# A change to a kernel

A Trainium2 kernel in raw Bass. Each change is traced through the code before it is run; then its result is given, and at the end why.

## The inputs

From the reference program:

~~~python
kernel_name = 'mk_conv_preact_d4_conv_nchw1024_r4_d78267'
~~~

The reference program's inputs, by name, type and shape:

~~~text
x: float32 [8, 256, 32, 32]
L0_conv_in_proj_w: float32 [768, 256]
L0_conv_in_proj_b: float32 [768]
L0_conv_dw_w: float32 [256, 1, 3]
L0_conv_dw_b: float32 [256]
L0_conv_dbc_w: float32 [34, 256]
L0_conv_dbc_b: float32 [34]
L0_conv_A_log: float32 [2, 8]
L0_conv_Dparam: float32 [2]
L0_conv_mobius: float32 [2, 4]
L0_conv_out_proj_w: float32 [256, 256]
L0_conv_out_proj_b: float32 [256]
L1_conv_gate_w: float32 [8, 256]
L1_conv_w1: float32 [8, 256, 256]
L1_conv_w2: float32 [8, 256, 256]
L1_conv_w3: float32 [8, 256, 256]
L2_conv_ow1: float32 [512, 256, 3, 3]
L2_conv_ob1: float32 [512]
L2_conv_w1: float32 [64, 256, 1, 1]
L2_conv_g1: float32 [64]
L2_conv_b1: float32 [64]
L2_conv_m1: float32 [64]
L2_conv_v1: float32 [64]
L2_conv_ow2: float32 [128, 64, 3, 3]
L2_conv_ob2: float32 [128]
L2_conv_w2: float32 [64, 64, 3, 3]
L2_conv_g2: float32 [64]
L2_conv_b2: float32 [64]
L2_conv_m2: float32 [64]
L2_conv_v2: float32 [64]
L2_conv_ow3: float32 [128, 64, 3, 3]
L2_conv_ob3: float32 [128]
L2_conv_w3: float32 [256, 64, 1, 1]
L2_conv_g3: float32 [256]
L2_conv_b3: float32 [256]
L2_conv_m3: float32 [256]
L2_conv_v3: float32 [256]
L3_conv_weights: float32 [256, 64]
~~~

## The kernel

This version passes the check below. Parts that the changes do not touch are left out, as marked.

~~~python
from contextlib import ExitStack
import concourse.bass as bass
from concourse import mybir
F32 = mybir.dt.float32
BF16 = mybir.dt.bfloat16
F32R = mybir.dt.float32r
ALU = mybir.AluOpType
ACT = mybir.ActivationFunctionType
AX = mybir.AxisListType.X
P = 128
B = 8
C = 256
KC = C // P
SIDE = 32
N = SIDE * SIDE
NT = N // P
HALF = 512
NH = N // HALF
PAD = SIDE + 2
HEADS = 2
S = 8
ROWS = 3 * S
DBC = 1 + 2 * S
E = 8
CM = 64
BLK = 32
NG = BLK // 4
# ... lines 28 to 33 stand in the diff
class Stage:
    def __init__(self, nc, ctx, tag):
        self.nc, self.ctx, self.tag, self.sems = nc, ctx, tag, {}
    def sb(self, name, shape, dt=F32):
        return self.ctx.enter_context(self.nc.sbuf_tensor(f"{self.tag}_{name}", shape, dt))
    def sem(self, name):
        if name not in self.sems:
            self.sems[name] = self.ctx.enter_context(self.nc.semaphore(f"{self.tag}_{name}"))
        return self.sems[name]
    def clear(self):
        for s in self.sems.values():
            self.nc.gpsimd.sem_clear(s)
        self.nc.all_engine_barrier()
class Chain:
    def __init__(self, eng, sem):
        self.eng, self.sem, self.n = eng, sem, 0
    def __call__(self, ins):
# ... lines 51 to 57 stand in the diff
        link(ins)
# ... lines 59 to 81 stand in the diff
                            ALU.pow).then_inc(st.sem("rstd"), 1)
def normalise(nc, out, x, moments, k):
    return nc.vector.tensor_scalar(out, x, moments[:, k, 3:4], moments[:, k, 7:8], ALU.subtract, ALU.mult)
def split_vector(nc, link, parts, full, rest):
    link(nc.vector.tensor_copy(parts[0], full))
    link(nc.vector.tensor_tensor(rest, full, parts[0], ALU.subtract))
    link(nc.vector.tensor_copy(parts[1], rest))
    return nc.vector.tensor_tensor(parts[2], rest, parts[1], ALU.subtract)
def image(ap, b):
    return ap[bass.ds(b, 1), :, :].rearrange("a (k p) n -> (a p) k n", p=P)
def build_scan_layer(nc, t, ps, xcur):
    with ExitStack() as ctx:
        st = Stage(nc, ctx, "l0")
        sem = st.sem
        sel = st.sb("sel", [3 * ROWS, ROWS, P], BF16)
        forward = st.sb("forward", [P, HEADS, NT, N], BF16)
        backward = st.sb("backward", [P, HEADS, NT, N], BF16)
        average = st.sb("average", [P, P])
        ident = st.sb("ident", [P, P])
        minus_half = st.sb("minus_half", [P, 4])
        in_w = st.sb("in_w", [P, KC, 3 * C])
        out_w = st.sb("out_w", [P, KC, C])
# ... lines 104 to 111 left out
        with ExitStack() as own:
            so = Stage(nc, own, "order")
# ... lines 114 to 126 left out
            loaded, chain = so.sem("loaded"), so.sem("chain")
            loads = [
# ... lines 129 to 147 left out
            with nc.Block() as block:
                n_loads = len(loads) + len(cols) + len(rest)
                @block.sync
                def _(sp):
                    for dst, src in loads:
                        sp.dma_start(dst[:, 0:src.shape[-1]], src).then_inc(loaded, 16)
                    for dst, name in cols:
                        sp.dma_start(dst[:, N:N + NT], t[name]).then_inc(loaded, 16)
                    for dst, src in rest:
                        sp.dma_start(dst, src).then_inc(loaded, 16)
                    sp.wait_ge(loaded, 16 * n_loads)
                @block.scalar
                def _(act):
                    act.wait_ge(loaded, 16 * n_loads)
                    nc.scalar.activation(decay[:, :, :], decay[:, :, :], ACT.Exp).then_inc(so.sem("decay_exp"), 1)
                @block.gpsimd
                def _(pool):
                    nc.gpsimd.memset(minus_half[:, :], -0.5).then_inc(so.sem("const"), 1)
                    nc.gpsimd.memset(ones[:, :], 1.0).then_inc(so.sem("const"), 1)
                    nc.gpsimd.memset(sc[:, :, 5], 0.5).then_inc(so.sem("const"), 1)
                    pool.wait_ge(so.sem("const"), 3)
                    pool.wait_ge(so.sem("det"), 1)
                    nc.gpsimd.tensor_tensor(sc[:, :, 4], sc[:, :, 4], sc[:, :, 5], ALU.pow).then_inc(so.sem("root"), 1)
                @block.vector
                def _(dve):
                    link = Chain(dve, chain)
                    tt, ts, stt = nc.vector.tensor_tensor, nc.vector.tensor_scalar, nc.vector.scalar_tensor_tensor
                    dve.wait_ge(so.sem("const"), 3)
                    dve.wait_ge(loaded, 16 * n_loads)
# ... lines 177 to 232 left out
                def _(pe):
                    pe.wait_ge(so.sem("const"), 3)
                    for h in range(HEADS):
                        pe.wait_ge(so.sem("diag_ready"), h + 1)
                        for c_ in range(NT):
                            ins = nc.tensor.matmul(ps[:, c_ * P:(c_ + 1) * P], ones[:, :], diag[:, c_, :],
                                                   start=True, stop=True)
                        ins.then_inc(so.sem("ranks_used"), 1)
            so.clear()
        x = st.sb("x", [P, KC, N])
        xn = st.sb("xn", [P, KC, N])
        stats = st.sb("stats", [P, KC, 6 * NH])
        moments = st.sb("moments", [P, KC, 8])
# ... lines 246 to 262 left out
        with nc.Fori(0, B) as b:
            with nc.Block() as block:
                @block.sync
                def _(sp):
                    sp.dma_start(x[:, :, :], image(t["x"], b)).then_inc(sem("x_loaded"), 16)
                    sp.wait_ge(sem("new_x"), KC)
                    sp.dma_start(image(xcur, b), x[:, :, :]).then_inc(sem("stored"), 16)
                    sp.wait_ge(sem("stored"), 16)
# ... lines 271 to 285 left out
                def _(act):
                    link = Chain(act, sem("act_chain"))
                    parts = [ssm[:, 0, 1:N + 1], ssm[:, 1, 1:N + 1], res[:, 0, :], res[:, 1, :], gate[:, 0, :], gate[:, 1, :]]
# ... lines 289 to 325 left out
                def _(dve):
                    link = Chain(dve, sem("dve_chain"))
                    tt, ts, stt = nc.vector.tensor_tensor, nc.vector.tensor_scalar, nc.vector.scalar_tensor_tensor
                    dve.wait_ge(sem("x_loaded"), 16)
                    norm_stats_vector(nc, dve, st, link, x, stats, moments, ps[:, 7 * HALF:8 * HALF])
                    for k in range(KC):
                        normalise(nc, xn[:, k, :], x[:, k, :], moments, k).then_inc(sem("xn_ready"), 1)
# ... lines 333 to 372 left out
                    for i in range(HEADS * S):
# ... lines 374 to 380 left out
                        nc.vector.tensor_tensor_scan(states[:, i % 2, :], ps[:, 0:2 * HALF], dbx[:, i % 2, :], 0.0,
                                                     ALU.mult, ALU.add).then_inc(sem("da_used"), 1)
# ... lines 383 to 389 left out
                    for h in range(HEADS):
                        stt(acc[:, h, :], xp[:, h, :], skip[:, h:h + 1], acc[:, h, :], ALU.mult,
                            ALU.add).then_inc(sem("y_ready"), 1)
# ... lines 393 to 398 left out
                    for h in range(HEADS):
# ... lines 400 to 403 left out
                        tt(xn[:, h, :], xn[:, h, :], res[:, h, :], ALU.add).then_inc(sem("mixed"), 1)
                    for m in range(KC):
                        dve.wait_ge(sem("out_ready"), m + 1)
                        tt(x[:, m, :], x[:, m, :], xf[:, m, :], ALU.add).then_inc(sem("new_x"), 1)
                @block.tensor
                def _(pe):
                    norm_stats_tensor(nc, pe, st, moments, average, ps[:, 7 * HALF:8 * HALF])
                    pe.wait_ge(sem("xn_ready"), KC)
# ... lines 412 to 445 left out
                    for h in range(HEADS):
                        pe.wait_ge(sem("xt3_ready"), h + 1)
                        for j in range(NH):
                            if h:
                                pe.wait_ge(sem("xp_ready"), j + 1)
                            else:
                                pe.wait_ge(sem("rows_p_ready"), NH + j + 1)
# ... lines 453 to 459 left out
                    for i in range(HEADS * S):
                        h, s = divmod(i, S)
                        for q, bank, ready, used in ((S + s, 2, "db_spread", "db_used"), (s, 0, "da_spread", "da_used"),
# ... lines 463 to 465 left out
                            for j in range(NH):
                                lo = (bank + j) * HALF
                                ins = nc.tensor.matmul(ps[:, lo:lo + HALF], sel[:, q, :],
# ... lines 469 to 471 left out
                    for h in range(HEADS):
                        pe.wait_ge(sem("y_ready"), h + 1)
                        for c_ in range(NT):
                            lo = h * N + c_ * P
                            ins = nc.tensor.transpose(ps[:, lo:lo + P], acc[:, h, c_ * P:(c_ + 1) * P], ident[:, :])
                        ins.then_inc(sem("y_turned"), 1)
                    for h in range(HEADS):
                        pe.wait_ge(sem("yt3_ready"), h + 1)
                        for j in range(NH):
                            lo = (4 + 2 * h + j) * HALF
                            for c_ in range(NT):
                                for i in range(3):
                                    ins = nc.tensor.matmul(ps[:, lo:lo + HALF], xt3[:, h, i, c_ * P:(c_ + 1) * P],
                                                           backward[:, h, c_, j * HALF:(j + 1) * HALF],
                                                           start=(c_ == 0 and i == 0), stop=(c_ == NT - 1 and i == 2))
                        ins.then_inc(sem("y_moved"), 1)
                    pe.wait_ge(sem("mixed"), HEADS)
                    for m in range(KC):
                        for j in range(NH):
                            for k in range(KC):
                                lo = m * N + j * HALF
                                ins = nc.tensor.matmul(ps[:, lo:lo + HALF], out_w[:, k, m * P:(m + 1) * P],
# ... lines 494 to 514 stand in the diff
        left = st.sb("left", [P, NT, E])
        work = st.sb("work", [P, NT, E])
        first = st.sb("first", [P, NT, E])
        best = st.sb("best", [P, NT, 6])
# ... lines 519 to 668 stand in the diff
        self.pos = st.sb("pos", [parts, N])
        self.parts2 = st.sb("parts2", [parts, 2, 2, N], F32R)
    def vector(self, nc, link, i, off, bias, grid):
        stt, ts = nc.vector.scalar_tensor_tensor, nc.vector.tensor_scalar
        high, low = (self.parts2[:, i % 2, j, :] for j in range(2))
        link(stt(self.pos[:, :], off, bias, grid, ALU.add, ALU.add))
        link(ts(self.pos[:, :], self.pos[:, :], 0.0, float(SIDE - 1), ALU.max, ALU.min))
        link(nc.vector.tensor_copy(high, self.pos[:, :]))
        return nc.vector.tensor_tensor(low, self.pos[:, :], high.bitcast(F32), ALU.subtract)
    def stored(self, q, i):
        return self.parts2[q * BLK:(q + 1) * BLK, i % 2, :, :].bitcast(F32)
def padded_rows(pad, j, tap):
# ... lines 681 to 690 stand in the diff
        sem = st.sem
        ow = st.sb("ow", [P, 2, KC, 9, 2, C], F32R)
        ob = st.sb("ob", [P, 2 * KC])
        grid = st.sb("grid", [P, 2, N])
        average = st.sb("average", [P, P])
        minus_half = st.sb("minus_half", [P, 4])
        pad = st.sb("pad", [P, IMGS, 2, KC, PAD, PAD], F32R)
        with ExitStack() as own:
            staged = own.enter_context(nc.sbuf_tensor("ow_staged", [P, KC, 9, 2, C], F32))
            ow_src = t["ow1"].rearrange("(k p) a y c -> p k a y c", p=P)
            loads = [
                (staged[:, 0], ow_src[:, 0]), (staged[:, 1], ow_src[:, 1]), (ob[:, :], t["ob1"]),
                (grid[:, 0, :], t["row_of"].partition_broadcast(P)), (grid[:, 1, :], t["col_of"].partition_broadcast(P)),
                (average[:, :], t["average"]),
            ]
            with nc.Block() as block:
                @block.sync
                def _(sp):
                    for dst, src in loads:
                        sp.dma_start(dst, src).then_inc(sem("loaded"), 16)
                @block.vector
                def _(dve):
                    link = Chain(dve, sem("dve_chain"))
                    dve.wait_ge(sem("loaded"), 16 * len(loads))
                    link(split_pair(nc, link, ow[:, 0], ow[:, 1], staged[:, :, :, :, :]))
                @block.gpsimd
                def _(pool):
                    nc.gpsimd.memset(minus_half[:, :], -0.5).then_inc(sem("const"), 1)
                    nc.gpsimd.memset(pad[:, :, :, :, :, :].bitcast(F32), 0.0).then_inc(sem("const"), 1)
                    pool.wait_ge(sem("const"), 2)
            st.clear()
        x = st.sb("x", [P, IMGS, KC, N])
        stats = st.sb("stats", [P, KC, 6 * NH])
        moments = st.sb("moments", [P, KC, 8])
        co = Coordinates(st, P)
        kinds = [(m, k, y) for m in range(IMGS) for k in range(KC) for y in range(2)]
        with nc.Fori(0, B // IMGS) as turn:
            b0 = turn * IMGS
            with nc.Block() as block:
                @block.sync
                def _(sp):
                    for m in range(IMGS):
                        sp.dma_start(x[:, m], image(xcur, b0 + m)).then_inc(sem(f"x_loaded{m}"), 16)
                    for m in range(IMGS):
                        sp.wait_ge(sem("xn_ready"), KC * (m + 1))
                        sp.dma_start(dense[bass.ds((b0 + m) * C, C), :].rearrange("(k p) n -> p k n", p=P),
                                     x[:, m]).then_inc(sem("stored"), 16)
                    for i, (m, k, y) in enumerate(kinds):
                        sp.wait_ge(sem("coords_ready"), i + 1)
                        for q in range(P // BLK):
                            blk = (b0 + m) * (C // BLK) + k * (P // BLK) + q
                            sp.dma_start(coords[bass.ds(blk, 1), y, :, :, :].rearrange("a s p n -> (a p) s n"),
                                         co.stored(q, i)).then_inc(sem(f"coords_stored{i}"), 16)
                    for i in range(len(kinds)):
                        sp.wait_ge(sem(f"coords_stored{i}"), 16 * (P // BLK))
                    sp.wait_ge(sem("stored"), 16 * IMGS)
                @block.gpsimd
                def _(pool):
                    for m in range(IMGS):
                        norm_stats_pool(nc, pool, st, moments, minus_half, m)
                @block.vector
                def _(dve):
                    link = Chain(dve, sem("dve_chain"))
                    for m in range(IMGS):
                        dve.wait_ge(sem(f"x_loaded{m}"), 16)
                        norm_stats_vector(nc, dve, st, link, x[:, m], stats, moments, ps[:, 7 * HALF:8 * HALF], m)
                        for k in range(KC):
                            normalise(nc, x[:, m, k, :], x[:, m, k, :], moments, k).then_inc(sem("xn_ready"), 1)
                            dve.wait_ge(sem("xn_ready"), m * KC + k + 1)
                            inner = [pad[:, m, i, k, 1:SIDE + 1, 1:SIDE + 1] for i in range(2)]
                            split_pair(nc, link, inner[0], inner[1], x[:, m, k, :].rearrange("p (y w) -> p y w", w=SIDE))\
                                .then_inc(sem("split_ready"), 1)
# ... lines 763 to 772 left out
                def _(pe):
                    for i, (m, k, y) in enumerate(kinds):
                        if i < IMGS:
                            norm_stats_tensor(nc, pe, st, moments, average, ps[:, 7 * HALF:8 * HALF], i)
                        if k == 0 and y == 0:
                            pe.wait_ge(sem("split_ready"), KC * (m + 1))
# ... lines 779 to 790 left out
def build_gather(nc, t, ps, dense, coords, gathered, blocks, tag):
    with ExitStack() as ctx:
        st = Stage(nc, ctx, tag)
        sem = st.sem
        spread_f = st.sb("spread_f", [P, 2, NG, P])
        spread = st.sb("spread", [P, 2, NG, P], F32R)
        fold = st.sb("fold", [P, NG, BLK])
        index = st.sb("index", [P, 1])
# ... lines 799 to 804 left out
        loads = [(spread_f[:, :, :, :], t["sel_spread"]), (fold[:, :, :], t["sel_fold"]), (index[:, :], t["minus_index"])]
        with nc.Block() as block:
            @block.sync
            def _(sp):
                for dst, src in loads:
                    sp.dma_start(dst, src).then_inc(sem("loaded"), 16)
            @block.vector
            def _(dve):
                dve.wait_ge(sem("loaded"), 16 * len(loads))
                nc.vector.tensor_copy(spread[:, :, :, :], spread_f[:, :, :, :]).then_inc(sem("spread_const"), 1)
                dve.wait_ge(sem("spread_const"), 1)
            @block.gpsimd
            def _(pool):
                nc.gpsimd.memset(img[:, :, :, :], 0.0).then_inc(sem("const"), 1)
                pool.wait_ge(sem("const"), 1)
        st.clear()
        steps = [(s, j, g, u) for s in range(SETS) for j in range(NH) for g in range(NG) for u in range(UNITS)]
        n = len(steps)
        per = NG * UNITS
        with nc.Fori(0, blocks // (SETS * UNITS)) as turn:
            n0 = turn * (SETS * UNITS)
            with nc.Block() as block:
                @block.sync
                def _(sp):
                    for s in range(SETS):
                        sp.dma_start(coord[:, s, :, :].bitcast(F32), coords[bass.ds(n0 + s * UNITS, UNITS), :, :, :, :]
                                     .rearrange("a y s p n -> (y s p) a n")).then_inc(sem(f"coord_loaded{s}"), 16)
                        src = dense[bass.ds((n0 + s * UNITS) * BLK, UNITS * BLK), :]\
# ... lines 833 to 941 left out
def build_middle(nc, t, ps, gathered, dense, coords, n):
    with ExitStack() as ctx:
        st = Stage(nc, ctx, f"o{n}")
        sem = st.sem
# ... lines 946 to 951 left out
        minus_half = st.sb("minus_half", [P, 1])
# ... lines 953 to 955 left out
        loads = [
# ... lines 957 to 963 left out
            def _(sp):
                for dst, src in loads:
                    sp.dma_start(dst, src).then_inc(sem("loaded"), 16)
            @block.gpsimd
            def _(pool):
                nc.gpsimd.memset(minus_half[:, :], -0.5).then_inc(sem("const"), 1)
                nc.gpsimd.memset(stack[:, :, :, :], 0.0).then_inc(sem("const"), 1)
                if n == 3:
                    nc.gpsimd.memset(x[:, :, :, :], 0.0).then_inc(sem("const"), 1)
                pool.wait_ge(sem("const"), n)
                pool.wait_ge(sem("bn_var"), 1)
                nc.gpsimd.tensor_tensor(bn[:, 3:4], bn[:, 2:3], minus_half[:, :], ALU.pow).then_inc(sem("bn_root"), 1)
            @block.vector
            def _(dve):
                dve.wait_ge(sem("loaded"), 16 * len(loads))
                link = Chain(dve, sem("dve_chain"))
                batch_norm_setup(nc, dve, link, sem, cols[:, :].unsqueeze(2), bn[:, :].unsqueeze(2), minus_half)
        st.clear()
        rows = HALF // SIDE
        with nc.Fori(0, B // PASS) as turn:
            b0 = turn * PASS
            with nc.Block() as block:
                @block.sync
                def _(sp):
                    for m in range(PASS):
# ... lines 989 to 992 left out
                        else:
                            src = gathered[bass.ds(b * CM, CM), :].rearrange("p (y w) -> p y w", w=SIDE)
# ... lines 995 to 1001 left out
                                     stack[0:CM, m, 1:SIDE + 1, 1:SIDE + 1]).then_inc(sem("stored"), 16)
# ... lines 1003 to 1009 left out
                    sp.wait_ge(sem("stored"), 16 * PASS)
                @block.scalar
                def _(act):
                    for m in range(PASS):
                        act.wait_ge(sem("conv_ready"), m + 1)
                        lo = (m % 2) * HALF
                        for j in range(NH):
                            for r in range(2):
                                part = slice(j * CM, (j + 1) * CM)
# ... lines 1019 to 1025 left out
                    link = Chain(dve, sem("dve_chain"))
# ... lines 1027 to 1062 left out
def build_last(nc, t, ps, xcur, gathered, out):
    with ExitStack() as ctx:
        st = Stage(nc, ctx, "l3")
        sem = st.sem
        w3 = st.sb("w3", [CM, C])
# ... lines 1068 to 1070 left out
        average = st.sb("average", [P, P])
        minus_half = st.sb("minus_half", [P, 4])
        x = st.sb("x", [P, KC, N])
        xn = st.sb("xn", [P, KC, N])
        stats = st.sb("stats", [P, KC, 6 * NH])
        moments = st.sb("moments", [P, KC, 8])
        h = st.sb("h", [CM, N])
        r = st.sb("r", [P, KC, N])
        loads = [
# ... lines 1080 to 1084 left out
            def _(sp):
                for dst, src in loads:
                    sp.dma_start(dst, src).then_inc(sem("loaded"), 16)
                sp.wait_ge(sem("loaded"), 16 * len(loads))
            @block.gpsimd
            def _(pool):
                nc.gpsimd.memset(minus_half[:, :], -0.5).then_inc(sem("const"), 1)
                pool.wait_ge(sem("const"), 1)
                pool.wait_ge(sem("bn_var"), 1)
                nc.gpsimd.tensor_tensor(bn[:, 3], bn[:, 2], minus_half[:, 0:KC], ALU.pow).then_inc(sem("bn_root"), 1)
            @block.vector
            def _(dve):
                dve.wait_ge(sem("loaded"), 16 * len(loads))
                link = Chain(dve, sem("dve_chain"))
                batch_norm_setup(nc, dve, link, sem, cols, bn, minus_half)
# ... lines 1100 to 1103 left out
                def _(sp):
                    sp.dma_start(h[:, :], gathered[bass.ds(b * CM, CM), :]).then_inc(sem("h_loaded"), 16)
                    sp.dma_start(x[:, :, :], image(xcur, b)).then_inc(sem("x_loaded"), 16)
                    sp.wait_ge(sem("new_x"), KC)
                    sp.dma_start(image(out, b), x[:, :, :]).then_inc(sem("stored"), 16)
                    sp.wait_ge(sem("stored"), 16)
                @block.gpsimd
                def _(pool):
                    norm_stats_pool(nc, pool, st, moments, minus_half)
                @block.scalar
                def _(act):
                    for m in range(KC):
                        act.wait_ge(sem("wide_ready"), m + 1)
                        nc.scalar.activation(r[:, m, :], ps[:, m * N:(m + 1) * N], ACT.Relu, bias=bn[:, 1, m:m + 1],
                                             scale=bn[:, 0, m:m + 1]).then_inc(sem("relu_ready"), 1)
                @block.vector
                def _(dve):
                    link = Chain(dve, sem("dve_chain"))
                    tt = nc.vector.tensor_tensor
                    dve.wait_ge(sem("x_loaded"), 16)
# ... lines 1124 to 1128 left out
                        normalise(nc, xn[:, k, :], x[:, k, :], moments, k).then_inc(sem("xn_ready"), 1)
                    for m in range(KC):
                        dve.wait_ge(sem("last_ready"), m + 1)
                        tt(x[:, m, :], ps[:, m * N:(m + 1) * N], x[:, m, :], ALU.add).then_inc(sem("new_x"), 1)
# ... lines 1133 to 1142 left out
                    pe.wait_ge(sem("xn_ready"), KC)
# ... lines 1144 to 1151 left out
LAYERS = "0123"
def kernel_program(nc, t, out):
    with ExitStack() as ctx:
        def dram(name, shape, dt=F32):
            return nc.dram_tensor(name, shape, dt, kind="Internal").ap()
        ps = ctx.enter_context(nc.psum_tensor("ps", [P, 8 * HALF], F32))
# ... lines 1158 to 1165 left out
        src = t["x"] if LAYERS == "23" else xcur
# ... lines 1167 to 1176 left out
def constants():
# ... lines 1178 to 1188 left out
    sel_experts = np.zeros((3 * E, E, P), np.float32)
    for e in range(E):
        sel_experts[e::E, e, :] = 1
    spread = np.zeros((P, 2, NG, P), np.float32)
# ... lines 1193 to 1257 left out
~~~

## The check

Each version is built for the chip and then run in the instruction-level simulator with its race detector on. The run must end, and the outputs must be finite and agree with the reference within bounds. A version can fail by a data race, a semaphore race, a deadlock, NaN or inf, wrong values, a read of memory that it has not written, or a refusal by the build. The simulator fills memory that was never written with NaN and refuses most reads of bytes that still belong to an earlier tile.

## Change 1, to the kernel above

~~~diff
--- before.py
+++ after.py
@@ -28,6 +28,7 @@
 UNITS = P // BLK
 SETS = 2
 IMGS = 2
+EXPERT_IMGS = 4
 PASS = 4
 GN_EPS = 1e-5
 BN_EPS = 1e-5
@@ -51,7 +52,7 @@
         self.n += 1
         ins.then_inc(self.sem, 1)
         self.eng.wait_ge(self.sem, self.n)
-def norm_stats_vector(nc, dve, st, link, x, stats, moments, psum, m=0):
+def norm_begin(nc, st, link, x, stats, moments):
     for k in range(KC):
         for h in range(NH):
             ins = nc.vector.bn_stats(stats[:, k, 6 * h:6 * h + 6], x[:, k, h * HALF:(h + 1) * HALF])
@@ -59,23 +60,33 @@
     for k in range(KC):
         link(nc.vector.bn_aggr(moments[:, k, 0:2], stats[:, k, :]))
     nc.vector.tensor_copy(moments[:, 0:KC, 2], moments[:, 0:KC, 0]).then_inc(st.sem("means_ready"), 1)
+def norm_spread(nc, dve, st, link, moments, psum, m=0):
     dve.wait_ge(st.sem("group_means"), m + 1)
     link(nc.vector.tensor_copy(moments[:, 0:KC, 3], psum[:, 0:KC]))
     link(nc.vector.tensor_tensor(moments[:, 0:KC, 4], moments[:, 0:KC, 0], moments[:, 0:KC, 3], ALU.subtract))
     link(nc.vector.tensor_tensor(moments[:, 0:KC, 4], moments[:, 0:KC, 4], moments[:, 0:KC, 4], ALU.mult))
     nc.vector.tensor_tensor(moments[:, 0:KC, 5], moments[:, 0:KC, 4], moments[:, 0:KC, 1],
                             ALU.add).then_inc(st.sem("spread_ready"), 1)
+def norm_end(nc, dve, st, moments, psum, m=0):
     dve.wait_ge(st.sem("group_vars"), m + 1)
     nc.vector.tensor_scalar(moments[:, 0:KC, 6], psum[:, 8:8 + KC], GN_EPS, None,
                             ALU.add).then_inc(st.sem("var_eps"), 1)
     dve.wait_ge(st.sem("rstd"), m + 1)
-def norm_stats_tensor(nc, pe, st, moments, average, psum, m=0):
+def norm_stats_vector(nc, dve, st, link, x, stats, moments, psum, m=0):
+    norm_begin(nc, st, link, x, stats, moments)
+    norm_spread(nc, dve, st, link, moments, psum, m)
+    norm_end(nc, dve, st, moments, psum, m)
+def norm_means_tensor(nc, pe, st, moments, average, psum, m=0):
     pe.wait_ge(st.sem("means_ready"), m + 1)
     nc.tensor.matmul(psum[:, 0:KC], average[:, :], moments[:, 0:KC, 2], start=True,
                      stop=True).then_inc(st.sem("group_means"), 1)
+def norm_vars_tensor(nc, pe, st, moments, average, psum, m=0):
     pe.wait_ge(st.sem("spread_ready"), m + 1)
     nc.tensor.matmul(psum[:, 8:8 + KC], average[:, :], moments[:, 0:KC, 5], start=True,
                      stop=True).then_inc(st.sem("group_vars"), 1)
+def norm_stats_tensor(nc, pe, st, moments, average, psum, m=0):
+    norm_means_tensor(nc, pe, st, moments, average, psum, m)
+    norm_vars_tensor(nc, pe, st, moments, average, psum, m)
 def norm_stats_pool(nc, pool, st, moments, minus_half, m=0):
     pool.wait_ge(st.sem("var_eps"), m + 1)
     nc.gpsimd.tensor_tensor(moments[:, 0:KC, 7], moments[:, 0:KC, 6], minus_half[:, 0:KC],
@@ -494,21 +505,55 @@
                                                        xn[:, k, j * HALF:(j + 1) * HALF], start=(k == 0), stop=(k == KC - 1))
                         ins.then_inc(sem("out_projected"), 1)
             st.clear()
+def split_pair(nc, link, high, low, full):
+    link(nc.vector.tensor_copy(high, full))
+    return nc.vector.tensor_tensor(low, full, high.bitcast(F32), ALU.subtract)
+PRODUCTS = ((0, 0), (0, 1), (1, 0))
 def build_expert_layer(nc, t, ps, src, dst):
     with ExitStack() as ctx:
         st = Stage(nc, ctx, "l1")
         sem = st.sem
-        w1 = st.sb("w1", [P, KC, E, C])
-        w3 = st.sb("w3", [P, KC, E, C])
-        w2 = st.sb("w2", [P, KC, E, C])
+        w1, w3, w2 = (st.sb(n, [P, 2, KC, E, C], F32R) for n in ("w1", "w3", "w2"))
         gate_w = st.sb("gate_w", [P, KC, E])
         sel = st.sb("sel", [3 * E, E, P], BF16)
         average = st.sb("average", [P, P])
         ident = st.sb("ident", [P, P], BF16)
         minus_half = st.sb("minus_half", [P, 4])
         index = st.sb("index", [P, E])
-        x = st.sb("x", [P, KC, N])
+        with ExitStack() as own:
+            staged = own.enter_context(nc.sbuf_tensor("w_staged", [P, 2, KC, E, C], F32))
+            loads = [
+                (gate_w[:, :, :], t["gate_w"].rearrange("(k p) e -> p k e", p=P)),
+                (sel[:, :, :], t["sel_experts"].bitcast(BF16)), (average[:, :], t["average"]),
+                (ident[:, :], t["ident_bf16"].bitcast(BF16)), (index[:, :], t["index"].partition_broadcast(P)),
+            ]
+            weights = ((w1, "w1"), (w3, "w3"), (w2, "w2"))
+            with nc.Block() as block:
+                @block.sync
+                def _(sp):
+                    for i, (_, name) in enumerate(weights):
+                        if i >= 2:
+                            sp.wait_ge(sem("weights_split"), i - 1)
+                        sp.dma_start(staged[:, i % 2], t[name].rearrange("(k p) e f -> p k e f", p=P))\
+                          .then_inc(sem(f"staged{i}"), 16)
+                    for to, of in loads:
+                        sp.dma_start(to, of).then_inc(sem("loaded"), 16)
+                    sp.wait_ge(sem("loaded"), 16 * len(loads))
+                @block.vector
+                def _(dve):
+                    link = Chain(dve, sem("dve_chain"))
+                    for i, (w, _) in enumerate(weights):
+                        dve.wait_ge(sem(f"staged{i}"), 16)
+                        split_pair(nc, link, w[:, 0], w[:, 1], staged[:, i % 2]).then_inc(sem("weights_split"), 1)
+                    dve.wait_ge(sem("weights_split"), 3)
+                @block.gpsimd
+                def _(pool):
+                    nc.gpsimd.memset(minus_half[:, :], -0.5).then_inc(sem("const"), 1)
+                    pool.wait_ge(sem("const"), 1)
+            st.clear()
+        x = st.sb("x", [P, 2, KC, N])
         xn = st.sb("xn", [P, KC, N])
+        pair = st.sb("pair", [P, 2, 2, KC, N], F32R)
         stats = st.sb("stats", [P, KC, 6 * NH])
         moments = st.sb("moments", [P, KC, 8])
         prob = st.sb("prob", [P, NT, E])
@@ -519,150 +564,198 @@
         comb = st.sb("comb", [P, NT, E])
         comb_rest = st.sb("comb_rest", [P, NT, E])
         comb3 = st.sb("comb3", [P, NT, 3, E], BF16)
-        comb_t = st.sb("comb_t", [3 * E, N], BF16)
+        comb_t = st.sb("comb_t", [3 * E, 2, N], BF16)
+        weight = st.sb("weight", [P, 2, HALF])
         act1 = st.sb("act1", [P, 2, HALF])
-        hid = st.sb("hid", [P, 2, HALF])
-        mixed = st.sb("mixed", [P, 2, HALF])
-        loads = [
-            (w1[:, :, :, :], t["w1"].rearrange("(k p) e f -> p k e f", p=P)),
-            (w3[:, :, :, :], t["w3"].rearrange("(k p) e f -> p k e f", p=P)),
-            (w2[:, :, :, :], t["w2"].rearrange("(k p) e f -> p k e f", p=P)),
-            (gate_w[:, :, :], t["gate_w"].rearrange("(k p) e -> p k e", p=P)),
-            (sel[:, :, :], t["sel_experts"].bitcast(BF16)), (average[:, :], t["average"]), (ident[:, :], t["ident_bf16"].bitcast(BF16)),
-            (index[:, :], t["index"].partition_broadcast(P)),
-        ]
-        with nc.Block() as block:
-            @block.sync
-            def _(sp):
-                for to, of in loads:
-                    sp.dma_start(to, of).then_inc(sem("loaded"), 16)
-                sp.wait_ge(sem("loaded"), 16 * len(loads))
-            @block.gpsimd
-            def _(pool):
-                nc.gpsimd.memset(minus_half[:, :], -0.5).then_inc(sem("const"), 1)
-                pool.wait_ge(sem("const"), 1)
-        st.clear()
-        steps = [(j, e, f) for j in range(NH) for e in range(E) for f in range(KC)]
-        with nc.Fori(0, B) as b:
+        mixed = st.sb("mixed", [P, HALF])
+        mixed2 = st.sb("mixed2", [P, 3, 2, HALF], F32R)
+        steps = [(m, j, e, f) for m in range(EXPERT_IMGS) for j in range(NH) for e in range(E) for f in range(KC)]
+        per = NH * E * KC
+        bank = lambda i: ps[:, i * HALF:(i + 1) * HALF]
+        small = bank(7)
+        AT = {"begin": 8, "means": 10, "spread": 11, "vars": 12, "end": 13, "logits": 15, "shift": 16, "exp": 17,
+              "choose": 18, "turn0": 21, "copy0": 22, "turn1": 23, "copy1": 24}
+        def parts_at(i, parts):
+            m, k = divmod(i, per)
+            out = [(p, 0) for p in parts] if i == 0 else []
+            if m + 1 < EXPERT_IMGS:
+                out += [(p, m + 1) for p in parts if AT[p] == k]
+            return out
+        with nc.Fori(0, B // EXPERT_IMGS) as turn:
+            b0 = turn * EXPERT_IMGS
             with nc.Block() as block:
                 @block.sync
                 def _(sp):
-                    sp.dma_start(x[:, :, :], image(src, b)).then_inc(sem("x_loaded"), 16)
-                    sp.wait_ge(sem("new_x"), NH * KC)
-                    sp.dma_start(image(dst, b), x[:, :, :]).then_inc(sem("stored"), 16)
-                    sp.wait_ge(sem("stored"), 16)
+                    for m in range(EXPERT_IMGS + 1):
+                        if m < EXPERT_IMGS:
+                            if m >= 2:
+                                sp.wait_ge(sem(f"stored{m - 2}"), 16)
+                            sp.dma_start(x[:, m % 2], image(src, b0 + m)).then_inc(sem(f"x_loaded{m}"), 16)
+                        if m:
+                            sp.wait_ge(sem("new_x"), NH * KC * m)
+                            sp.dma_start(image(dst, b0 + m - 1), x[:, (m - 1) % 2]).then_inc(sem(f"stored{m - 1}"), 16)
+                    for m in range(max(0, EXPERT_IMGS - 2), EXPERT_IMGS):
+                        sp.wait_ge(sem(f"stored{m}"), 16)
                 @block.gpsimd
                 def _(pool):
-                    norm_stats_pool(nc, pool, st, moments, minus_half)
+                    for m in range(EXPERT_IMGS):
+                        norm_stats_pool(nc, pool, st, moments, minus_half, m)
                 @block.scalar
                 def _(act):
-                    act.wait_ge(sem("shifted"), 1)
-                    nc.scalar.activation(prob[:, :, :], prob[:, :, :], ACT.Exp).then_inc(sem("exped"), 1)
-                    act.wait_ge(sem("comb_turned"), 1)
-                    nc.scalar.activation(comb_t[:, :], ps[0:3 * E, 0:N], ACT.Copy).then_inc(sem("comb_t_ready"), 1)
-                    for i, (j, e, f) in enumerate(steps):
+                    def router(part, m):
+                        if part == "exp":
+                            act.wait_ge(sem("shifted"), m + 1)
+                            nc.scalar.activation(prob[:, :, :], prob[:, :, :], ACT.Exp).then_inc(sem("exped"), 1)
+                        else:
+                            h = int(part[-1])
+                            act.wait_ge(sem("comb_turned"), 2 * m + h + 1)
+                            nc.scalar.activation(comb_t[:, m % 2, h * HALF:(h + 1) * HALF], small[0:3 * E, :],
+                                                 ACT.Copy).then_inc(sem("comb_t_ready"), 1)
+                    for i, (m, j, e, f) in enumerate(steps):
+                        for p in parts_at(i, ("exp", "copy0", "copy1")):
+                            router(*p)
+                        if f == 0:
+                            act.wait_ge(sem("weight_spread"), i // KC + 1)
+                            if i >= 2 * KC:
+                                act.wait_ge(sem("mixed_ready"), i - KC)
+                            nc.scalar.activation(weight[:, (i // KC) % 2, :], bank(4), ACT.Copy).then_inc(sem("weight_ready"), 1)
                         act.wait_ge(sem("up_ready"), i + 1)
                         if i >= 2:
-                            act.wait_ge(sem("hid_ready"), i - 1)
-                        nc.scalar.activation(act1[:, i % 2, :], ps[:, (i % 2) * HALF:(i % 2 + 1) * HALF],
-                                             ACT.Gelu).then_inc(sem("gelu_ready"), 1)
+                            act.wait_ge(sem("mixed_ready"), i - 1)
+                        nc.scalar.activation(act1[:, i % 2, :], bank(i % 2), ACT.Gelu).then_inc(sem("gelu_ready"), 1)
                 @block.vector
                 def _(dve):
                     link = Chain(dve, sem("dve_chain"))
                     tt, ts, stt = nc.vector.tensor_tensor, nc.vector.tensor_scalar, nc.vector.scalar_tensor_tensor
                     def spread(v):
                         return v.unsqueeze(2).to_broadcast([P, NT, E])
-                    dve.wait_ge(sem("x_loaded"), 16)
-                    norm_stats_vector(nc, dve, st, link, x, stats, moments, ps[:, 7 * HALF:8 * HALF])
-                    for k in range(KC):
-                        normalise(nc, xn[:, k, :], x[:, k, :], moments, k).then_inc(sem("xn_ready"), 1)
-                    dve.wait_ge(sem("logits_ready"), 1)
-                    logits = ps[:, 6 * HALF:6 * HALF + NT * E].rearrange("p (t e) -> p t e", t=NT)
-                    link(nc.vector.tensor_reduce(best[:, :, 0], logits, AX, ALU.max))
-                    tt(prob[:, :, :], logits, spread(best[:, :, 0]), ALU.subtract).then_inc(sem("shifted"), 1)
-                    dve.wait_ge(sem("exped"), 1)
-                    link(nc.vector.tensor_reduce(best[:, :, 1], prob[:, :, :], AX, ALU.add))
-                    link(nc.vector.reciprocal(best[:, :, 1], best[:, :, 1]))
-                    link(tt(prob[:, :, :], prob[:, :, :], spread(best[:, :, 1]), ALU.mult))
-                    link(nc.vector.tensor_copy(left[:, :, :], prob[:, :, :]))
-                    link(nc.vector.memset(comb[:, :, :], 0.0))
-                    idx = index[:, :].unsqueeze(1).to_broadcast([P, NT, E])
-                    for r in range(2):
-                        link(nc.vector.tensor_reduce(best[:, :, 2 + r], left[:, :, :], AX, ALU.max))
-                        link(tt(work[:, :, :], left[:, :, :], spread(best[:, :, 2 + r]), ALU.not_equal))
-                        link(stt(work[:, :, :], work[:, :, :], float(E), idx, ALU.mult, ALU.add))
-                        link(nc.vector.tensor_reduce(best[:, :, 4], work[:, :, :], AX, ALU.min))
-                        link(tt(first[:, :, :], idx, spread(best[:, :, 4]), ALU.is_equal))
-                        link(stt(left[:, :, :], first[:, :, :], -2.0, left[:, :, :], ALU.mult, ALU.add))
-                        link(tt(first[:, :, :], first[:, :, :], prob[:, :, :], ALU.mult))
-                        link(tt(comb[:, :, :], comb[:, :, :], first[:, :, :], ALU.add))
-                    link(tt(best[:, :, 5], best[:, :, 2], best[:, :, 3], ALU.add))
-                    link(nc.vector.reciprocal(best[:, :, 5], best[:, :, 5]))
-                    link(tt(comb[:, :, :], comb[:, :, :], spread(best[:, :, 5]), ALU.mult))
-                    split_vector(nc, link, [comb3[:, :, i, :] for i in range(3)], comb[:, :, :],
-                                 comb_rest[:, :, :]).then_inc(sem("comb3_ready"), 1)
-                    for i, (j, e, f) in enumerate(steps):
+                    def choose(m):
+                        dve.wait_ge(sem("exped"), m + 1)
+                        link(nc.vector.tensor_reduce(best[:, :, 1], prob[:, :, :], AX, ALU.add))
+                        link(nc.vector.reciprocal(best[:, :, 1], best[:, :, 1]))
+                        link(tt(prob[:, :, :], prob[:, :, :], spread(best[:, :, 1]), ALU.mult))
+                        link(nc.vector.tensor_copy(left[:, :, :], prob[:, :, :]))
+                        link(nc.vector.memset(comb[:, :, :], 0.0))
+                        idx = index[:, :].unsqueeze(1).to_broadcast([P, NT, E])
+                        for r in range(2):
+                            link(nc.vector.tensor_reduce(best[:, :, 2 + r], left[:, :, :], AX, ALU.max))
+                            link(tt(work[:, :, :], left[:, :, :], spread(best[:, :, 2 + r]), ALU.not_equal))
+                            link(stt(work[:, :, :], work[:, :, :], float(E), idx, ALU.mult, ALU.add))
+                            link(nc.vector.tensor_reduce(best[:, :, 4], work[:, :, :], AX, ALU.min))
+                            link(tt(first[:, :, :], idx, spread(best[:, :, 4]), ALU.is_equal))
+                            link(stt(left[:, :, :], first[:, :, :], -2.0, left[:, :, :], ALU.mult, ALU.add))
+                            link(tt(first[:, :, :], first[:, :, :], prob[:, :, :], ALU.mult))
+                            link(tt(comb[:, :, :], comb[:, :, :], first[:, :, :], ALU.add))
+                        link(tt(best[:, :, 5], best[:, :, 2], best[:, :, 3], ALU.add))
+                        link(nc.vector.reciprocal(best[:, :, 5], best[:, :, 5]))
+                        link(tt(comb[:, :, :], comb[:, :, :], spread(best[:, :, 5]), ALU.mult))
+                        split_vector(nc, link, [comb3[:, :, i, :] for i in range(3)], comb[:, :, :],
+                                     comb_rest[:, :, :]).then_inc(sem("comb3_ready"), 1)
+                    def router(part, m):
+                        if part == "begin":
+                            dve.wait_ge(sem(f"x_loaded{m}"), 16)
+                            norm_begin(nc, st, link, x[:, m % 2], stats, moments)
+                        elif part == "spread":
+                            norm_spread(nc, dve, st, link, moments, small, m)
+                        elif part == "end":
+                            norm_end(nc, dve, st, moments, small, m)
+                            for k in range(KC):
+                                normalise(nc, xn[:, k, :], x[:, m % 2, k, :], moments, k).then_inc(sem("xn_ready"), 1)
+                            dve.wait_ge(sem("xn_ready"), KC * (m + 1))
+                            split_pair(nc, link, pair[:, m % 2, 0], pair[:, m % 2, 1], xn[:, :, :]).then_inc(sem("pair_ready"), 1)
+                        elif part == "shift":
+                            dve.wait_ge(sem("logits_ready"), m + 1)
+                            logits = small[:, 64:64 + NT * E].rearrange("p (t e) -> p t e", t=NT)
+                            link(nc.vector.tensor_reduce(best[:, :, 0], logits, AX, ALU.max))
+                            tt(prob[:, :, :], logits, spread(best[:, :, 0]), ALU.subtract).then_inc(sem("shifted"), 1)
+                        else:
+                            choose(m)
+                    def new_x(k):
+                        m, j, _, _ = steps[k]
+                        dve.wait_ge(sem("down_done"), k + 1)
+                        for c in range(KC):
+                            part = x[:, m % 2, c, j * HALF:(j + 1) * HALF]
+                            nc.vector.tensor_tensor(part, bank(5 + c), part, ALU.add).then_inc(sem("new_x"), 1)
+                    for i, (m, j, e, f) in enumerate(steps):
+                        for p in parts_at(i, ("begin", "spread", "end", "shift", "choose")):
+                            router(*p)
                         dve.wait_ge(sem("gelu_ready"), i + 1)
-                        link(tt(hid[:, i % 2, :], ps[:, (2 + i % 2) * HALF:(3 + i % 2) * HALF], act1[:, i % 2, :], ALU.mult))
-                        ins = nc.vector.memset(best[:, 0, 0:1], 0.0)
-                        ins.then_inc(sem("hid_ready"), 1)
-                        dve.wait_ge(sem("weight_spread"), i // KC + 1)
-                        if i >= 2:
-                            dve.wait_ge(sem("down_done"), i - 1)
-                        tt(mixed[:, i % 2, :], ps[:, 4 * HALF:5 * HALF], hid[:, i % 2, :],
-                           ALU.mult).then_inc(sem("mixed_ready"), 1)
-                        if i % (E * KC) == E * KC - 1:
-                            dve.wait_ge(sem("down_done"), i + 1)
-                            for m in range(KC):
-                                tt(x[:, m, j * HALF:(j + 1) * HALF], ps[:, (5 + m) * HALF:(6 + m) * HALF],
-                                   x[:, m, j * HALF:(j + 1) * HALF], ALU.add).then_inc(sem("new_x"), 1)
+                        link(tt(act1[:, i % 2, :], bank(2 + i % 2), act1[:, i % 2, :], ALU.mult))
+                        dve.wait_ge(sem("weight_ready"), i // KC + 1)
+                        tt(mixed[:, :], act1[:, i % 2, :], weight[:, (i // KC) % 2, :], ALU.mult).then_inc(sem("mixed_ready"), 1)
+                        dve.wait_ge(sem("mixed_ready"), i + 1)
+                        if i >= 3:
+                            dve.wait_ge(sem("down_done"), i - 2)
+                        split_pair(nc, link, mixed2[:, i % 3, 0, :], mixed2[:, i % 3, 1, :], mixed[:, :])\
+                            .then_inc(sem("split_ready"), 1)
+                        dve.wait_ge(sem("split_ready"), i + 1)
+                        k = i - 3
+                        if k >= 0 and (k + 1) % (E * KC) == 0:
+                            new_x(k)
+                    new_x(len(steps) - 1)
                 @block.tensor
                 def _(pe):
-                    norm_stats_tensor(nc, pe, st, moments, average, ps[:, 7 * HALF:8 * HALF])
-                    pe.wait_ge(sem("xn_ready"), KC)
-                    for c_ in range(NT):
-                        for k in range(KC):
-                            lo = 6 * HALF + c_ * E
-                            ins = nc.tensor.matmul(ps[:, lo:lo + E], xn[:, k, c_ * P:(c_ + 1) * P], gate_w[:, k, :],
-                                                   start=(k == 0), stop=(k == KC - 1))
-                    ins.then_inc(sem("logits_ready"), 1)
-                    pe.wait_ge(sem("comb3_ready"), 1)
-                    for c_ in range(NT):
-                        ins = nc.tensor.matmul(ps[0:3 * E, c_ * P:(c_ + 1) * P],
-                                               comb3[:, c_, :, :].rearrange("p a e -> p (a e)"), ident[:, :],
-                                               start=True, stop=True)
-                    ins.then_inc(sem("comb_turned"), 1)
-                    pe.wait_ge(sem("comb_t_ready"), 1)
+                    def router(part, m):
+                        if part == "means":
+                            norm_means_tensor(nc, pe, st, moments, average, small, m)
+                        elif part == "vars":
+                            norm_vars_tensor(nc, pe, st, moments, average, small, m)
+                        elif part == "logits":
+                            pe.wait_ge(sem("xn_ready"), KC * (m + 1))
+                            for c_ in range(NT):
+                                for k in range(KC):
+                                    lo = 64 + c_ * E
+                                    ins = nc.tensor.matmul(small[:, lo:lo + E], xn[:, k, c_ * P:(c_ + 1) * P],
+                                                           gate_w[:, k, :], start=(k == 0), stop=(k == KC - 1))
+                            ins.then_inc(sem("logits_ready"), 1)
+                        else:
+                            h = int(part[-1])
+                            pe.wait_ge(sem("comb3_ready"), m + 1)
+                            if h:
+                                pe.wait_ge(sem("comb_t_ready"), 2 * m + 1)
+                            for c_ in range(NT // 2):
+                                ins = nc.tensor.matmul(small[0:3 * E, c_ * P:(c_ + 1) * P],
+                                                       comb3[:, h * NT // 2 + c_, :, :].rearrange("p a e -> p (a e)"),
+                                                       ident[:, :], start=True, stop=True)
+                            ins.then_inc(sem("comb_turned"), 1)
                     def up(i):
-                        j, e, f = steps[i]
+                        m, j, e, f = steps[i]
+                        if i % per == 0:
+                            pe.wait_ge(sem("pair_ready"), m + 1)
+                        if f == 0:
+                            pe.wait_ge(sem("comb_t_ready"), 2 * m + 2)
+                            if i:
+                                pe.wait_ge(sem("weight_ready"), i // KC)
+                            nc.tensor.matmul(bank(4), sel[:, e, :], comb_t[:, m % 2, j * HALF:(j + 1) * HALF],
+                                             start=True, stop=True).then_inc(sem("weight_spread"), 1)
                         if i >= 2:
-                            pe.wait_ge(sem("hid_ready"), i - 1)
-                        for bank, w in ((0, w1), (2, w3)):
-                            lo = (bank + i % 2) * HALF
+                            pe.wait_ge(sem("mixed_ready"), i - 1)
+                        for b_, w in ((0, w1), (2, w3)):
                             for k in range(KC):
-                                ins = nc.tensor.matmul(ps[:, lo:lo + HALF], w[:, k, e, f * P:(f + 1) * P],
-                                                       xn[:, k, j * HALF:(j + 1) * HALF], start=(k == 0), stop=(k == KC - 1))
+                                for r, (a, c) in enumerate(PRODUCTS):
+                                    ins = nc.tensor.matmul(bank(b_ + i % 2), w[:, a, k, e, f * P:(f + 1) * P],
+                                                           pair[:, m % 2, c, k, j * HALF:(j + 1) * HALF],
+                                                           start=(k == 0 and r == 0), stop=(k == KC - 1 and r == 2))
                         ins.then_inc(sem("up_ready"), 1)
                     def down(i):
-                        j, e, f = steps[i]
-                        if f == 0:
-                            if i:
-                                pe.wait_ge(sem("mixed_ready"), i)
-                            nc.tensor.matmul(ps[:, 4 * HALF:5 * HALF], sel[:, e, :], comb_t[:, j * HALF:(j + 1) * HALF],
-                                             start=True, stop=True).then_inc(sem("weight_spread"), 1)
-                        pe.wait_ge(sem("mixed_ready"), i + 1)
-                        if e == 0 and f == 0 and j:
-                            pe.wait_ge(sem("new_x"), KC * j)
-                        for m in range(KC):
-                            lo = (5 + m) * HALF
-                            ins = nc.tensor.matmul(ps[:, lo:lo + HALF], w2[:, f, e, m * P:(m + 1) * P], mixed[:, i % 2, :],
-                                                   start=(e == 0 and f == 0), stop=(e == E - 1 and f == KC - 1))
+                        m, j, e, f = steps[i]
+                        pe.wait_ge(sem("split_ready"), i + 1)
+                        if e == 0 and f == 0 and i:
+                            pe.wait_ge(sem("new_x"), KC * (i // (E * KC)))
+                        for c in range(KC):
+                            for r, (a, d) in enumerate(PRODUCTS):
+                                ins = nc.tensor.matmul(bank(5 + c), w2[:, a, f, e, c * P:(c + 1) * P], mixed2[:, i % 3, d, :],
+                                                       start=(e == 0 and f == 0 and r == 0),
+                                                       stop=(e == E - 1 and f == KC - 1 and r == 2))
                         ins.then_inc(sem("down_done"), 1)
-                    up(0)
                     for i in range(len(steps)):
-                        if i + 1 < len(steps):
-                            up(i + 1)
-                        down(i)
+                        for p in parts_at(i, ("means", "vars", "logits", "turn0", "turn1")):
+                            router(*p)
+                        up(i)
+                        if i >= 2:
+                            down(i - 2)
+                    down(len(steps) - 2)
+                    down(len(steps) - 1)
             st.clear()
 class Coordinates:
     def __init__(self, st, parts):
@@ -681,10 +774,6 @@
     dy, dx = divmod(tap, 3)
     rows = HALF // SIDE
     return pad[:, j * rows + dy:j * rows + dy + rows, dx:dx + SIDE]
-def split_pair(nc, link, high, low, full):
-    link(nc.vector.tensor_copy(high, full))
-    return nc.vector.tensor_tensor(low, full, high.bitcast(F32), ALU.subtract)
-PRODUCTS = ((0, 0), (0, 1), (1, 0))
 def build_offsets_1(nc, t, ps, xcur, dense, coords):
     with ExitStack() as ctx:
         st = Stage(nc, ctx, "o1")
~~~

### Trace

**Step 1. The diff in order.**
- `EXPERT_IMGS = 4` is added.
- `norm_stats_vector` and `norm_stats_tensor` are cut into begin/spread/end and means/vars, with wrappers of the old names.
- `split_pair` and `PRODUCTS` move up, text unchanged.
- Expert weights become `[P, 2, KC, E, C]` F32R, filled through `w_staged` with semaphores `staged0..2` and `weights_split`.
- New or resized buffers: `x` 2 slots, `pair` 2, `comb_t` 2, `weight` 2, `mixed` 1, `mixed2` 3. `hid` goes.
- Each turn does 4 images, 128 steps, with routing of image m+1 placed by `AT`. Banks: 0-1 w1, 2-3 w3, 4 weight, 5-6 down, 7 (`small`) norm, logits and turn.
- Semaphores `hid_ready` goes; `weight_ready`, `split_ready`, `pair_ready`, `x_loaded{m}`, `stored{m}` come.

**Step 2. The norm split.** The wrappers call the pieces in the old order with the same `m`, so other layers issue the same instructions. `split_pair` has no module-level dependence except `F32`, defined at the top.

**Step 3. Space.** Weights take 3 × 32768 = 98304 B. Small constants take about 2.9 KB, `x` 16384, `xn` 8192, `pair` 32768, `comb_t`, `weight` and `act1` 4096 each, `mixed` 2048, `mixed2` 12288, and the routing tiles about 2.3 KB. The sum is near 187.5 KB of decimal bytes, against about 208 KiB usable per the Trainium skill's SBUF page. During setup, `w_staged` (32768) stands only beside 101 KB.

**Step 4. Weight staging.** Can the DMA for w2 overwrite slot 0 while w1 is being split? `sp.wait_ge(sem("weights_split"), i - 1)` at i=2 waits for 1, set by the final subtract of w1, and its copy is earlier and linked. Slot 1 is loaded only once. Each `staged{i}` has one DMA and a full wait of 16. DVE waits for 3 splits, then `st.clear()` has a barrier, so `x` and `pair` may reuse the bytes.

**Step 5. Input and output slots.** SP issues load0, load1, waits `new_x` 4, store0, waits `stored0`, load2 into slot 0, and so on through store3. Does DVE's begin for image 2 precede what load2 needs? Begin sits at step 32+8=40. The last `new_x` of image 0 is k=31, called at i=34. Load2 is therefore reachable. Image 3 is alike: begin at 72, `new_x(63)` at 66. Stores 0 and 1 are waited inside the loop, 2 and 3 after it. If `src` and `dst` are one DRAM tensor, overlapping transfers touch different images.

**Step 6. Up pipeline.** PE `up(i)` writes banks i%2 and 2+i%2 after `mixed_ready >= i-1`, so the two products of step i-2 have finished on DVE. That step read bank 2+i%2, and had waited for `gelu_ready`, so ACT's read of bank i%2 is done as well. ACT overwrites `act1[i%2]` under the same count. The in-place product is linked before `mixed` is computed. Step 0 needs no such wait; step 64 waits 63; step 127 waits 126.

**Step 7. Weight spread.** Bank 4 is rewritten at f==0 after `weight_ready >= i//KC`, the copies of all earlier experts. ACT at i=4 writes `weight[0]`, last read by steps 0 and 1. It waits `mixed_ready >= 2`, exactly those two. At i=126, it waits 124, covering steps 122 and 123. DVE waits `weight_ready >= i//KC + 1` before reading. No gap appears.

**Step 8. Down pipeline.** `mixed` is single-buffered: DVE waits `split_ready >= i+1` before the next step rewrites it. `mixed2[i%3]` at i=3 waits `down_done >= 1`, i.e. down(0) finished. Down accumulates over 16 steps × 3 products; start is only at e=f=r=0 for each of banks 5 and 6, which fits the first-matmul flag rule of the Trainium skill's PSUM page.

**Step 9. Can DVE and PE block each other at a half boundary?** i=18: PE runs up(18), then down(16), which waits `new_x >= 2`. DVE step 18 needs up(18), already issued, and `down_done >= 16`, given by down(15) in PE step 17. Then `new_x(15)` adds 2 and releases down(16). The tail works too: `down(126)` and `down(127)` wait `split_ready` 127 and 128, and `new_x(127)` waits 128. Count of `new_x` is 8 × 2 = 16, which SP's last wait of 16 matches.

**Step 10. Router order across engines.** For image m+1, DVE begins at 8, PE means 10, DVE spread 11, PE vars 12, DVE end 13, PE logits 15, DVE shift 16, ACT exp 17, DVE choose 18, PE turn0 21, ACT copy0 22, PE turn1 23, ACT copy1 24. Each waiter stands later than its producer. PE at step 12 waits DVE's start of step 11, which needs only up(10) and down(7). ACT exp at 17 precedes its gelu(17), and waits only for shift at the start of DVE 16. DVE choose at 18 needs exp, which stands before gelu(17). At i=0 all thirteen parts run in order on their engines. No cycle is found.

**Step 11. Bank 7.** DVE reads means before `spread_ready`, vars before `var_eps`, and the logits before `shifted`; each following PE write waits on something downstream. turn1 waits `comb_t_ready >= 2m+1`, so ACT has finished the first half. Could means of image 2 (step 42) meet copy1 of image 1? `up(32)` waits `comb_t_ready >= 4`. ACT and DVE never read bank 7 together, since copies follow `comb3_ready`, issued after DVE's last read.

**Step 12. Routing buffers.** `pair[(m+1)%2]` is rewritten at step 13 of image m; DVE has by then `gelu_ready` beyond every up of image m-1. `xn` is rewritten only after the earlier `logits_ready`. `comb3` for m+1 is rewritten at step 18, after PE's turns for image m, which precede an up that DVE has followed. `comb_t[(m+1)%2]` was last read in image m-1, behind `weight_spread` waits on ACT. The moments column 7 is safe since `xn_ready` is awaited.

**Step 13. Values and operands.** Turn half h uses `comb3` index 4h+c_, giving 512 columns, and `comb_t` receives the matching half. `w2[:, a, f, e, ...]` contracts hidden half f as before. The three products drop only low×low. All F32R operands are written by DVE copies or subtracts into F32R tiles, the form `ow` already has. Every DVE product has at most one PSUM input. `image(dst, b0 + m - 1)` subtracts from a loop expression; how the builder takes that is not shown, a small residual risk.

**Step 14. Weighing.** No fault was followed to an end. The riskiest new access is DVE's rewrite of `mixed2[i%3]` against a down two steps behind, closed by `dve.wait_ge(sem("down_done"), i - 2)`; next is bank 7 sharing, closed by `pe.wait_ge(sem("comb_t_ready"), 2 * m + 2)`. The forecast is a pass.

Verdict before the run: it passes the check (chance of passing: 88 in 100).

### Result

The version passed the check.

## Why change 1 passed

A near version deadlocked:

~~~text
DeadlockException: Deadlock detected!
simulate(): machine quiescent with 50 timeline(s) still parked — deadlock:
  core 0 I-1535: parked on SemWait { wait: SyncWait { sync_type: semaphore, id: 163, ant_name: Some("l1_new_x"), wait_mode: sem_ge_imm, wait_value: Some(4), wait_reg: None }, receive_overhead_ns: 0 }
  core 0 I-1567: parked on SemWait { wait: SyncWait { sync_type: semaphore, id: 170, ant_name: Some("l1_var_eps"), wait_mode: sem_ge_imm, wait_value: Some(3), wait_reg: None }, receive_overhead_ns: 35 }
[cut]
~~~

From that version to this one:

~~~diff
--- before.py
+++ after.py
@@ -574,6 +574,6 @@
         bank = lambda i: ps[:, i * HALF:(i + 1) * HALF]
         small = bank(7)
-        AT = {"begin": 1, "means": 3, "spread": 4, "vars": 5, "end": 6, "logits": 8, "shift": 9, "exp": 10, "choose": 11,
-              "turn0": 14, "copy0": 15, "turn1": 16, "copy1": 17}
+        AT = {"begin": 8, "means": 10, "spread": 11, "vars": 12, "end": 13, "logits": 15, "shift": 16, "exp": 17,
+              "choose": 18, "turn0": 21, "copy0": 22, "turn1": 23, "copy1": 24}
         def parts_at(i, parts):
             m, k = divmod(i, per)
~~~

The tightest place is the position of `"begin"` for image m+1 on DVE. `x` has two slots, so SP loads image 2 only after `sp.wait_ge(sem(f"stored{m - 2}"), 16)`. That store waits for `new_x` 4. DVE makes the last two of those four increments itself: `new_x(k)` runs for k=31 at i=34, because `k = i - 3`.

With `"begin": 8`, DVE waits for `x_loaded2` at i=32+8=40, after i=34. For image 3 the pair is 72 and 66. `AT = {"begin": 8, ...` keeps this right.

The near version had `"begin": 1`, so DVE waited for `x_loaded2` at i=33, one step before it could call `new_x(31)`. SP is parked on `l1_new_x` at 4, as the message shows. Pool is parked on `l1_var_eps` at 3, the wait for m=2, whose normalisation never began. DVE's own wait on `x_loaded2` is likely among the cut lines.

Image 1 did not hang at `"begin": 1`, since its load waits for no store. The deciding rule comes from the code: one in-order DVE stream must not wait for something that needs its own later increment.

On a chip. No chip run of this version is shown, and a pass in the simulator leaves that open.

The trace in hindsight. The forecast was right. Step 5 decided it: it set DVE's begin at 40 against `new_x` at 34, and 72 against 66, which is the margin that the near version lost. Step 14 is false in "against a down two steps behind": the wait `i - 2` covers down(i-3), the last reader of that `mixed2` slot, three steps behind. Step 2 is false in that `F32` is the only module-level name `split_pair` needs: it also uses `ALU`, which is likewise defined at the top, so the move stays harmless. Step 14 also ranked that access and bank 7 as riskiest, while the near run points at the begin position. The doubt in step 13 about `image(dst, b0 + m - 1)` is settled for the build and the simulator. No step rested on left-out lines.

To carry over. When the next image's work is interleaved into a software-pipelined loop with two input slots, compare the step where an engine first waits for the reloaded slot with the step where that same engine's delayed result frees it, and include the pipeline lag.
